# Softplus part of the scan's tail stage: the exponential moves into PSUM bank F2, with its correction and the B/C projection rescheduled around it

A Trainium2 kernel in raw Bass, reviewed for correctness before it was run.

## The reference

~~~python
import numpy as np
import jax
import jax.numpy as jnp
def _softmax(x, axis=-1):
    return jax.nn.softmax(x, axis=axis)
def _gelu(x):
    return jax.nn.gelu(x, approximate=True)
def _silu(x):
    return jax.nn.silu(x)
def _sigmoid(x):
    return jax.nn.sigmoid(x)
def _layernorm(x, axis=-1, eps=1e-05):
    m = jnp.mean(x, axis=axis, keepdims=True)
    v = jnp.var(x, axis=axis, keepdims=True)
    return (x - m) / jnp.sqrt(v + eps)
def _scatter_add(tgt, idx, src, axis=0):
    return tgt.at[idx].add(src)
def _segment_sum(src, seg, n):
    return jax.ops.segment_sum(src, seg, n)
kernel_name = 'mk_conv_preact_d2_conv_nchw512_r4_bf2af3'
def setup_inputs(seed: int=0):
    np.random.seed(seed)
    _w = jnp.asarray
    def _rec_inputs():
        import jax
        import jax.numpy as jnp
        _gk = jax.random.key(seed)
        x = -0.0003929 + 0.9999 * jax.random.normal(jax.random.fold_in(_gk, 1), (8, 128, 16, 16), jnp.float32)
        return x
    x = _rec_inputs()
    def _L0_conv_setup():
        import jax, jax.numpy as jnp
        import numpy as np
        DIM = 128
        HEADS = 8
        HEAD_DIM = DIM // HEADS
        SCALE = HEAD_DIM ** (-0.5)
        B, H, W = (8, 16, 16)
        def rotate_every_two(x):
            x1 = x[..., ::2]
            x2 = x[..., 1::2]
            return jnp.stack([-x2, x1], axis=-1).reshape(x.shape)
        def theta_shift(x, sin, cos):
            return x * cos + rotate_every_two(x) * sin
        key = jax.random.key(seed)
        ks = jax.random.split(key, 6)
        N = H * W
        x = jax.random.normal(ks[0], (B, DIM, H, W), jnp.float32)
        sin = jax.random.uniform(ks[1], (N, HEAD_DIM), jnp.float32, minval=-1.0, maxval=1.0)
        cos = jax.random.uniform(ks[2], (N, HEAD_DIM), jnp.float32, minval=-1.0, maxval=1.0)
        w_qkvo = jax.random.normal(ks[3], (4 * DIM, DIM), jnp.float32) * DIM ** (-0.5)
        b_qkvo = jnp.zeros((4 * DIM,), jnp.float32)
        w_lepe = jax.random.normal(ks[4], (DIM, 1, 5, 5), jnp.float32) * 0.1
        b_lepe = jnp.zeros((DIM,), jnp.float32)
        w_proj = jax.random.normal(ks[5], (DIM, DIM), jnp.float32) * DIM ** (-0.5)
        b_proj = jnp.zeros((DIM,), jnp.float32)
        return dict(x=x, sin=sin, cos=cos, w_qkvo=w_qkvo, b_qkvo=b_qkvo, w_lepe=w_lepe, b_lepe=b_lepe, w_proj=w_proj, b_proj=b_proj)
    _L0_conv_all = _L0_conv_setup()
    _L0_conv_in = {k: v for k, v in _L0_conv_all.items() if k in ('sin', 'cos', 'w_qkvo', 'b_qkvo', 'w_lepe', 'b_lepe', 'w_proj', 'b_proj')}
    del _L0_conv_all
    def _L1_conv_setup():
        import jax, jax.numpy as jnp
        import numpy as np
        INPUT_DIM = 128
        OUTPUT_DIM = 128
        D_STATE = 16
        D_CONV = 4
        EXPAND = 2
        D_MODEL = INPUT_DIM // 4
        D_INNER = EXPAND * D_MODEL
        DT_RANK = (D_MODEL + 15) // 16
        def layernorm(x, w, b, eps=1e-05):
            mu = jnp.mean(x, axis=-1, keepdims=True)
            var = jnp.var(x, axis=-1, keepdims=True)
            return (x - mu) * jax.lax.rsqrt(var + eps) * w + b
        def selective_scan(u, delta, A, Bm, Cm, Dp):
            N, L, d = u.shape
            s = A.shape[1]
            def step(h, inp):
                u_t, d_t, B_t, C_t = inp
                h = jnp.exp(d_t[:, :, None] * A) * h + (d_t * u_t)[:, :, None] * B_t[:, None, :]
                y = jnp.einsum('nds,ns->nd', h, C_t)
                return (h, y)
            h0 = jnp.zeros((N, d, s), u.dtype)
            xs = (u.transpose(1, 0, 2), delta.transpose(1, 0, 2), Bm.transpose(1, 0, 2), Cm.transpose(1, 0, 2))
            _, ys = jax.lax.scan(step, h0, xs)
            return ys.transpose(1, 0, 2) + u * Dp
        def mamba(xc, W_in, conv_w, conv_b, W_x, W_dt, b_dt, A_log, Dp, W_out):
            d_inner = W_in.shape[0] // 2
            d_conv = conv_w.shape[-1]
            d_state = A_log.shape[1]
            dt_rank = W_dt.shape[1]
            xz = xc @ W_in.T
            xp, z = jnp.split(xz, 2, axis=-1)
            xt = xp.transpose(0, 2, 1)
            xt = jax.lax.conv_general_dilated(xt, conv_w, window_strides=(1,), padding=[(d_conv - 1, 0)], dimension_numbers=('NCH', 'OIH', 'NCH'), feature_group_count=d_inner)
            xt = jax.nn.silu(xt + conv_b[None, :, None])
            xs = xt.transpose(0, 2, 1)
            dbl = xs @ W_x.T
            dt = dbl[..., :dt_rank]
            Bm = dbl[..., dt_rank:dt_rank + d_state]
            Cm = dbl[..., dt_rank + d_state:]
            delta = jax.nn.softplus(dt @ W_dt.T + b_dt)
            A = -jnp.exp(A_log)
            y = selective_scan(xs, delta, A, Bm, Cm, Dp)
            y = y * jax.nn.silu(z)
            return y @ W_out.T
        key = jax.random.key(seed)
        ks = jax.random.split(key, 10)
        r = lambda k, s, sc=0.02: jax.random.normal(k, s, dtype=jnp.float32) * sc
        return {'x': jax.random.normal(ks[0], (8, INPUT_DIM, 16, 16), dtype=jnp.float32), 'norm_w': jnp.ones((INPUT_DIM,), jnp.float32), 'norm_b': jnp.zeros((INPUT_DIM,), jnp.float32), 'W_in': r(ks[1], (2 * D_INNER, D_MODEL)), 'conv_w': r(ks[2], (D_INNER, 1, D_CONV), 0.1), 'conv_b': jnp.zeros((D_INNER,), jnp.float32), 'W_x': r(ks[3], (DT_RANK + 2 * D_STATE, D_INNER)), 'W_dt': r(ks[4], (D_INNER, DT_RANK), 0.1), 'b_dt': r(ks[5], (D_INNER,), 0.5), 'A_log': jnp.log(jnp.broadcast_to(jnp.arange(1, D_STATE + 1, dtype=jnp.float32), (D_INNER, D_STATE))), 'D': jnp.ones((D_INNER,), jnp.float32), 'W_out': r(ks[6], (D_MODEL, D_INNER)), 'proj_w': r(ks[7], (OUTPUT_DIM, INPUT_DIM)), 'proj_b': jnp.zeros((OUTPUT_DIM,), jnp.float32), 'skip_scale': jnp.ones((1,), jnp.float32)}
    _L1_conv_all = _L1_conv_setup()
    _L1_conv_in = {k: v for k, v in _L1_conv_all.items() if k in ('norm_w', 'norm_b', 'W_in', 'conv_w', 'conv_b', 'W_x', 'W_dt', 'b_dt', 'A_log', 'D', 'W_out', 'proj_w', 'proj_b', 'skip_scale')}
    del _L1_conv_all
    return {'x': x, 'L0_conv_sin': _L0_conv_in['sin'], 'L0_conv_cos': _L0_conv_in['cos'], 'L0_conv_w_qkvo': _L0_conv_in['w_qkvo'], 'L0_conv_b_qkvo': _L0_conv_in['b_qkvo'], 'L0_conv_w_lepe': _L0_conv_in['w_lepe'], 'L0_conv_b_lepe': _L0_conv_in['b_lepe'], 'L0_conv_w_proj': _L0_conv_in['w_proj'], 'L0_conv_b_proj': _L0_conv_in['b_proj'], 'L1_conv_norm_w': _L1_conv_in['norm_w'], 'L1_conv_norm_b': _L1_conv_in['norm_b'], 'L1_conv_W_in': _L1_conv_in['W_in'], 'L1_conv_conv_w': _L1_conv_in['conv_w'], 'L1_conv_conv_b': _L1_conv_in['conv_b'], 'L1_conv_W_x': _L1_conv_in['W_x'], 'L1_conv_W_dt': _L1_conv_in['W_dt'], 'L1_conv_b_dt': _L1_conv_in['b_dt'], 'L1_conv_A_log': _L1_conv_in['A_log'], 'L1_conv_D': _L1_conv_in['D'], 'L1_conv_W_out': _L1_conv_in['W_out'], 'L1_conv_proj_w': _L1_conv_in['proj_w'], 'L1_conv_proj_b': _L1_conv_in['proj_b'], 'L1_conv_skip_scale': _L1_conv_in['skip_scale']}
def reference(x, L0_conv_sin, L0_conv_cos, L0_conv_w_qkvo, L0_conv_b_qkvo, L0_conv_w_lepe, L0_conv_b_lepe, L0_conv_w_proj, L0_conv_b_proj, L1_conv_norm_w, L1_conv_norm_b, L1_conv_W_in, L1_conv_conv_w, L1_conv_conv_b, L1_conv_W_x, L1_conv_W_dt, L1_conv_b_dt, L1_conv_A_log, L1_conv_D, L1_conv_W_out, L1_conv_proj_w, L1_conv_proj_b, L1_conv_skip_scale):
    import jax
    import jax.numpy as jnp
    def _L0_conv_ref(x, sin, cos, w_qkvo, b_qkvo, w_lepe, b_lepe, w_proj, b_proj):
        import jax, jax.numpy as jnp
        import numpy as np
        DIM = 128
        HEADS = 8
        HEAD_DIM = DIM // HEADS
        SCALE = HEAD_DIM ** (-0.5)
        B, H, W = (8, 16, 16)
        def rotate_every_two(x):
            x1 = x[..., ::2]
            x2 = x[..., 1::2]
            return jnp.stack([-x2, x1], axis=-1).reshape(x.shape)
        def theta_shift(x, sin, cos):
            return x * cos + rotate_every_two(x) * sin
        Bx, C, Hx, Wx = x.shape
        N = Hx * Wx
        qkvo = jnp.einsum('bchw,oc->bohw', x, w_qkvo) + b_qkvo[None, :, None, None]
        qkv = qkvo[:, :3 * DIM]
        o = qkvo[:, 3 * DIM:]
        v_sp = qkv[:, 2 * DIM:3 * DIM]
        lepe = jax.lax.conv_general_dilated(v_sp, w_lepe, window_strides=(1, 1), padding=((2, 2), (2, 2)), dimension_numbers=('NCHW', 'OIHW', 'NCHW'), feature_group_count=DIM) + b_lepe[None, :, None, None]
        qkv5 = qkv.reshape(Bx, 3, HEADS, HEAD_DIM, N).transpose(1, 0, 2, 4, 3)
        q, k, v = (qkv5[0], qkv5[1], qkv5[2])
        q = jax.nn.elu(q) + 1.0
        k = jax.nn.elu(k) + 1.0
        q_mean = q.mean(axis=-2, keepdims=True)
        eff = SCALE * jnp.einsum('bnod,bntd->bnot', q_mean, k)
        eff = jax.nn.softmax(eff, axis=-1).swapaxes(-1, -2)
        k = k * eff * N
        q_rope = theta_shift(q, sin, cos)
        k_rope = theta_shift(k, sin, cos)
        z = 1.0 / (jnp.einsum('bntd,bnod->bnto', q, k.mean(axis=-2, keepdims=True)) + 1e-06)
        inv_sqrt_n = N ** (-0.5)
        kv = jnp.einsum('bntd,bnte->bnde', k_rope * inv_sqrt_n, v * inv_sqrt_n)
        res = jnp.einsum('bntd,bnde->bnte', q_rope, kv) * z
        res = res.transpose(0, 1, 3, 2).reshape(Bx, DIM, Hx, Wx)
        res = res + lepe
        out = jnp.einsum('bchw,oc->bohw', res * o, w_proj) + b_proj[None, :, None, None]
        return out
    def _L1_conv_ref(x, norm_w, norm_b, W_in, conv_w, conv_b, W_x, W_dt, b_dt, A_log, D, W_out, proj_w, proj_b, skip_scale):
        import jax, jax.numpy as jnp
        import numpy as np
        INPUT_DIM = 128
        OUTPUT_DIM = 128
        D_STATE = 16
        D_CONV = 4
        EXPAND = 2
        D_MODEL = INPUT_DIM // 4
        D_INNER = EXPAND * D_MODEL
        DT_RANK = (D_MODEL + 15) // 16
        def layernorm(x, w, b, eps=1e-05):
            mu = jnp.mean(x, axis=-1, keepdims=True)
            var = jnp.var(x, axis=-1, keepdims=True)
            return (x - mu) * jax.lax.rsqrt(var + eps) * w + b
        def selective_scan(u, delta, A, Bm, Cm, Dp):
            N, L, d = u.shape
            s = A.shape[1]
            def step(h, inp):
                u_t, d_t, B_t, C_t = inp
                h = jnp.exp(d_t[:, :, None] * A) * h + (d_t * u_t)[:, :, None] * B_t[:, None, :]
                y = jnp.einsum('nds,ns->nd', h, C_t)
                return (h, y)
            h0 = jnp.zeros((N, d, s), u.dtype)
            xs = (u.transpose(1, 0, 2), delta.transpose(1, 0, 2), Bm.transpose(1, 0, 2), Cm.transpose(1, 0, 2))
            _, ys = jax.lax.scan(step, h0, xs)
            return ys.transpose(1, 0, 2) + u * Dp
        def mamba(xc, W_in, conv_w, conv_b, W_x, W_dt, b_dt, A_log, Dp, W_out):
            d_inner = W_in.shape[0] // 2
            d_conv = conv_w.shape[-1]
            d_state = A_log.shape[1]
            dt_rank = W_dt.shape[1]
            xz = xc @ W_in.T
            xp, z = jnp.split(xz, 2, axis=-1)
            xt = xp.transpose(0, 2, 1)
            xt = jax.lax.conv_general_dilated(xt, conv_w, window_strides=(1,), padding=[(d_conv - 1, 0)], dimension_numbers=('NCH', 'OIH', 'NCH'), feature_group_count=d_inner)
            xt = jax.nn.silu(xt + conv_b[None, :, None])
            xs = xt.transpose(0, 2, 1)
            dbl = xs @ W_x.T
            dt = dbl[..., :dt_rank]
            Bm = dbl[..., dt_rank:dt_rank + d_state]
            Cm = dbl[..., dt_rank + d_state:]
            delta = jax.nn.softplus(dt @ W_dt.T + b_dt)
            A = -jnp.exp(A_log)
            y = selective_scan(xs, delta, A, Bm, Cm, Dp)
            y = y * jax.nn.silu(z)
            return y @ W_out.T
        B, C, H, W = x.shape
        L = H * W
        xf = x.reshape(B, C, L).transpose(0, 2, 1)
        xn = layernorm(xf, norm_w, norm_b)
        c4 = C // 4
        ch = jnp.stack(jnp.split(xn, 4, axis=2), axis=0)
        ch = ch.reshape(4 * B, L, c4)
        y = mamba(ch, W_in, conv_w, conv_b, W_x, W_dt, b_dt, A_log, D, W_out)
        y = y + skip_scale * ch
        y = y.reshape(4, B, L, c4).transpose(1, 2, 0, 3).reshape(B, L, C)
        y = layernorm(y, norm_w, norm_b)
        y = y @ proj_w.T + proj_b
        out = y.transpose(0, 2, 1).reshape(B, proj_w.shape[0], H, W)
        return out
    def _gn(v, G=32, eps=1e-05):
        B_, C_, H_, W_ = v.shape
        g = v.reshape(B_, G, C_ // G, H_, W_)
        m = jnp.mean(g, axis=(2, 3, 4), keepdims=True)
        s = jnp.var(g, axis=(2, 3, 4), keepdims=True)
        return ((g - m) / jnp.sqrt(s + eps)).reshape(v.shape)
    def _ln_c(v, eps=1e-06):
        m = jnp.mean(v, axis=1, keepdims=True)
        s = jnp.var(v, axis=1, keepdims=True)
        return (v - m) / jnp.sqrt(s + eps)
    def _ln_t(v, eps=1e-05):
        m = jnp.mean(v, axis=-1, keepdims=True)
        s = jnp.var(v, axis=-1, keepdims=True)
        return (v - m) / jnp.sqrt(s + eps)
    def _to_tokens(v):
        B_, C_, H_, W_ = v.shape
        return v.reshape(B_, C_, H_ * W_).transpose(0, 2, 1)
    def _from_tokens(t, like):
        B_, C_, H_, W_ = like.shape
        return t.transpose(0, 2, 1).reshape(B_, C_, H_, W_)
    x = x + _L0_conv_ref(_gn(x), L0_conv_sin, L0_conv_cos, L0_conv_w_qkvo, L0_conv_b_qkvo, L0_conv_w_lepe, L0_conv_b_lepe, L0_conv_w_proj, L0_conv_b_proj)
    x = x + _L1_conv_ref(_gn(x), L1_conv_norm_w, L1_conv_norm_b, L1_conv_W_in, L1_conv_conv_w, L1_conv_conv_b, L1_conv_W_x, L1_conv_W_dt, L1_conv_b_dt, L1_conv_A_log, L1_conv_D, L1_conv_W_out, L1_conv_proj_w, L1_conv_proj_b, L1_conv_skip_scale)
    return x
_drawn_inputs = setup_inputs
def setup_inputs(seed=0):
    import zlib
    import numpy as np
    out = dict(_drawn_inputs(seed))
    spreads = {'L0_conv_b_qkvo': (0.0, 0.1),
     'L0_conv_b_lepe': (0.0, 0.1),
     'L0_conv_b_proj': (0.0, 0.1),
     'L1_conv_norm_w': (1.0, 0.2),
     'L1_conv_norm_b': (0.0, 0.1),
     'L1_conv_conv_b': (0.0, 0.8),
     'L1_conv_D': (1.0, 0.6),
     'L1_conv_proj_b': (0.0, 0.1)}
    factors = {'L1_conv_W_in': 8.0,
     'L1_conv_conv_w': 8.0,
     'L1_conv_W_x': 8.0,
     'L1_conv_W_dt': 8.0,
     'L1_conv_b_dt': 8.0,
     'L1_conv_A_log': 8.0,
     'L1_conv_W_out': 8.0}
    for name, (base, spread) in spreads.items():
        noise = np.random.default_rng([zlib.crc32(name.encode()), seed]).standard_normal(out[name].shape)
        drawn = base * np.exp(spread * noise) if base else spread * noise
        out[name] = jnp.asarray(drawn.astype(out[name].dtype))
    for name, factor in factors.items():
        out[name] = (out[name] * factor).astype(out[name].dtype)
    return out
~~~

## The kernel before

This version passed the check below.

Parts that the change does not touch are left out, as marked.

~~~python
from contextlib import ExitStack
import concourse.bass as bass
from concourse import mybir
F32 = mybir.dt.float32
BF16 = mybir.dt.bfloat16
ALU = mybir.AluOpType
ACT = mybir.ActivationFunctionType
AX_X = mybir.AxisListType.X
P = 128
B, C, H, W = 8, 128, 16, 16
T = H * W
HEADS, HD = 8, 16
Q, CM = 4, 32
DI, DS, DCONV, DTR = 64, 16, 4, 2
GROUPS, DD = 8, 8
KS, PAD = 5, 2
WP = W + 2 * PAD
PATCH = ((0, 0), (0, 1), (0, 3), (1, 3))
PLACES = ((0, 0), (0, 1), (1, -1), (1, 1), (2, 0), (3, -1), (3, 1), (4, 0))
ROUNDS = len(PLACES)
SHIFTS = [y * WP + x for y, x in PATCH]
GN_EPS = LN_EPS = 1e-5
LOADS = 4
# ... lines 24 to 34 left out
CC, CC_COLS = columns([("group", P), ("eps", 1), ("ident", P), ("head", P), ("headq", P), ("rot", P), ("groupsum", P),
                       ("center", P), ("mean", P), ("half", P), ("zeps", 1), ("pick", 4 * P), ("place", P),
                       ("ident32", CM)])
def block_kernel(nc, x, w0, w1, cc, out):
    with ExitStack() as ctx:
        def sb(name, shape, dt=F32):
            return ctx.enter_context(nc.sbuf_tensor(name, shape, dt))
        sems = {}
        def S(name):
            if name not in sems:
                sems[name] = ctx.enter_context(nc.semaphore(name))
            return sems[name]
        X = sb("X", [P, B, T])
        W0s, W1s, CCs = sb("W0s", [P, W0_COLS]), sb("W1s", [P, W1_COLS]), sb("CCs", [P, CC_COLS])
        gst, gmv, gin = sb("gst", [P, B, 6]), sb("gmv", [P, B, 2]), sb("gin", [P, B, 2])
        gavg, gnv, gln, grs, gsq = (sb(n, [P, B, w]) for n, w in
                                    (("gavg", 2), ("gnv", 1), ("gln", 1), ("grs", 1), ("gsq", 1)))
        wpatch = sb("wpatch", [P, Q * ROUNDS, CM])
        wtap = sb("wtap", [P, DI])
        wdt = sb("wdt", [P, P])
        negA0, negA = sb("negA0", [P, GROUPS]), sb("negA", [P, GROUPS])
        bout = sb("bout", [P, 1])
        cwout = sb("cwout", [P, 2, P])
        dsel = sb("dsel", [P, 4, CM])
        xg0, e_qk, r_qk = sb("xg0", [P, T]), sb("e_qk", [P, 2, T]), sb("r_qk", [P, 2, T])
        QK, kraw = sb("QK", [P, 2, T]), sb("kraw", [P, T])
        qsum, Mq, nmx, Ex, sumE, rE, ksum, Mk = (sb(n, [P, w]) for n, w in (
            ("qsum", 1), ("Mq", P), ("nmx", 1), ("Ex", T), ("sumE", 1), ("rE", 1), ("ksum", 1), ("Mk", P)))
        vS, oS = sb("vS", [P, T]), [sb(f"oS_{j}", [P, T]) for j in range(2)]
        vpad = sb("vpad", [P, WP * WP + SHIFTS[-1]])
        V4 = sb("V4", [P, Q, WP * WP])
        t1, t2 = sb("t1", [P, 2, T]), sb("t2", [P, 2, T])
        QKR = [sb(f"QKR_{j}", [P, 2, T]) for j in range(2)]
        lz, zS = sb("lz", [P, T]), [sb(f"zS_{j}", [P, T]) for j in range(2)]
        KVT, KVM = sb("KVT", [P, 4, P]), [sb(f"KVM_{j}", [P, P]) for j in range(2)]
        u1, u2, u3 = sb("u1", [P, T]), sb("u2", [P, T]), sb("u3", [P, T])
        x1sq, gi, ga, nv, lnv, rs = (sb(n, [P, w]) for n, w in (
            ("x1sq", T), ("gi", 2), ("ga", 2), ("nv", 1), ("lnv", 1), ("rs", 1)))
        xg, sq, lr, rr, xl = (sb(n, [P, T]) for n in ("xg", "sq", "lr", "rr", "xl"))
        XN = [sb(f"XN_{j}", [P, DCONV - 1 + T]) for j in range(2)]
        XN4 = sb("XN4", [P, Q, T])
        xk = [sb(f"xk_{j}", [P, T]) for j in range(2)]
        xs = [sb(f"xs_{j}", [P, 2, T]) for j in range(2)]
        zs = [sb(f"zs_{j}", [P, 2, T]) for j in range(2)]
        ab, rl, em, lnu, um1, cor, dl1 = (sb(n, [P, 2 * T]) for n in ("ab", "rl", "em", "lnu", "um1", "cor", "dl1"))
        delta = sb("delta", [P, 2 * T])
        du = [sb(f"du_{j}", [P, 2 * T]) for j in range(2)]
        dlt = [sb(f"dlt_{k}", [P, 4, T]) for k in range(LOADS)]
        bc = sb("bc", [2 * 2 * DS, 2 * T])
        Bs = [sb(f"Bs_{j}", [P, 2, 2 * T]) for j in range(2)]
        Cs = [sb(f"Cs_{j}", [P, 2, 2 * T]) for j in range(2)]
        dec = [sb(f"dec_{j}", [P, 4, T]) for j in range(4)]
        hst = [sb(f"hst_{j}", [P, 4 * T]) for j in range(4)]
        y2 = sb("y2", [P, 2, T])
        sq2, lr2, rr2, xl2 = (sb(n, [P, T]) for n in ("sq2", "lr2", "rr2", "xl2"))
        F0, F1, F2, Y = (ctx.enter_context(nc.psum_tensor(n, [P, 512], F32)) for n in ("F0", "F1", "F2", "Y"))
        DU = ctx.enter_context(nc.psum_tensor("DU", [P, 2, 2, 2 * T], F32))
        def flat(ap):
            return ap.rearrange("p a t -> p (a t)")
        def wt(name, i=0, n=None, rows=P):
            for tile, table in ((W0s, W0), (W1s, W1), (CCs, CC)):
                if name in table:
                    a, w = table[name]
                    n = w if n is None else n
                    return tile[0:rows, a + i:a + i + n]
        def wait(eng, name, count):
            if not isinstance(count, int) or count > 0:
                eng.wait_ge(S(name), count)
        def begin(chain, b, j, at=0):
            steps = chain(b, j)
            return [steps, at + next(steps, IDLE), at]
        def segment(works, s):
            for work in works:
                while work[1] == s:
                    work[1] = work[2] + next(work[0], IDLE)
        def periods(eng, chains, start, unit, finish):
            weights, front, mid, tail, back = chains
            def run(works, last):
                for s in range(last):
                    segment(works, s)
            def period(b, j, ahead=3, behind=True):
# ... lines 116 to 139 left out
        SIDES = 4
        SEGMENTS = SIDES * GROUPS
        IDLE = 100 * SEGMENTS
        PROLOGUE = ((18, 48, 88), (48, 88), (90,), (29,))
        LAG = 1
        LEAD = 2
        v_dram = nc.dram_tensor("v_scratch", [P, WP * WP + SHIFTS[-1]], F32).ap()
        xn_dram = nc.dram_tensor("xn_scratch", [P, DCONV - 1 + T], F32).ap()
        delta_dram = nc.dram_tensor("delta_scratch", [2, DI, 2, 2 * T], F32).ap()
        bc_dram = nc.dram_tensor("bc_scratch", [2, DS, 2 * 2 * T], F32).ap()
        x_dram = x.rearrange("b c h w -> c b (h w)")
        out_dram = out.rearrange("b c h w -> c b (h w)")
        block = ctx.enter_context(nc.Block())
        @block.sync
        def _(sp):
            sp.dma_start(X[:, 0:1, :], x_dram[:, 0:1, :]).then_inc(S("x0_loaded"), 16)
            cc_first = CC["ident"][0]
            sp.dma_start(CCs[:, 0:cc_first], cc[:, 0:cc_first]).then_inc(S("group_loaded"), 16)
            cc_split = CC["pick"][0]
            sp.dma_start(CCs[:, cc_first:cc_split], cc[:, cc_first:cc_split]).then_inc(S("cc_loaded"), 16)
            sp.dma_start(X[:, 1:, :], x_dram[:, 1:, :]).then_inc(S("x_loaded"), 16)
            sp.dma_start(CCs[:, cc_split:], cc[:, cc_split:]).then_inc(S("w1_loaded"), 16)
            sp.dma_start(W1s[:], w1).then_inc(S("w1_loaded"), 16)
            def front(b, j):
                yield 11
                sp.wait_ge(S("vpad_ready"), b + 1)
                sp.dma_start(v_dram, vpad[:]).then_inc(S("v_out"), 16)
                yield 20
                sp.wait_ge(S("v_out"), 16 * (b + 1))
                for n, off in enumerate(SHIFTS):
                    sp.dma_start(V4[CM * n:CM * n + CM, :, :],
                                 v_dram[:, off:off + WP * WP].rearrange("(q c) n -> c q n", q=Q)).then_inc(
                                     S("v_shifted"), 16)
            def mid(b, j):
                yield 24
                sp.wait_ge(S("xn_ready"), b + 1)
                sp.dma_start(xn_dram, XN[j][:]).then_inc(S("xn_out"), 16)
                yield 24
                sp.wait_ge(S("xn_out"), 16 * (b + 1))
                for k in range(DCONV):
                    sp.dma_start(XN4[CM * k:CM * k + CM, :, :],
                                 xn_dram[:, k:k + T].rearrange("(q c) t -> c q t", q=Q)).then_inc(S("xn_shifted"), 16)
            def tail(b, j):
                yield 7
                sp.wait_ge(S("bc_ready"), b + 1)
                sp.dma_start(bc_dram.rearrange("w s (h n) -> h (w s) n", h=2), bc[:]).then_inc(S("bc_out"), 16)
                yield 11
                sp.wait_ge(S("bc_out"), 16 * (b + 1))
                for which, copies in enumerate((Bs[j], Cs[j])):
                    sp.dma_start(flat(copies[:]), bc_dram[which].unsqueeze(1).broadcast_to(
                        [DS, DD, 2 * 2 * T])).then_inc(S("bc_copied"), 16)
                yield 14
                sp.wait_ge(S("delta_ready"), b + 1)
                wait(sp, "decay_ready", GROUPS * (b - 1))
                for half in range(2):
                    sp.dma_start(delta_dram[j, :, half, :], delta[DI * half:DI * half + DI, :]).then_inc(
                        S("delta_out"), 16)
            def back(b, j):
                yield 31
                sp.wait_ge(S("f2_read"), b + 2)
                sp.dma_start(out_dram[:, bass.ds(b, 1), :], X[:, bass.ds(b, 1), :]).then_inc(S("stored"), 16)
            def load_delta(b, j, g):
                if g == 0:
                    sp.wait_ge(S("delta_out"), 16 * 2 * (b + 1))
                wait(sp, "decay_ready", GROUPS * b + g - LOADS + 1)
                rows = delta_dram[j, DD * g:DD * g + DD].rearrange("d h n -> d (h n)")
                sp.dma_start(flat(dlt[g % LOADS][:]), rows.unsqueeze(0).broadcast_to([DS, DD, 4 * T])).then_inc(
                    S(f"delta_copied_{g % LOADS}"), 16)
            def start():
                for g in range(LOADS):
                    load_delta(0, 0, g)
            def unit(b, j, g, side, more):
                side()
                side()
                if g + LOADS < GROUPS:
                    load_delta(b, j, g + LOADS)
                elif more:
                    load_delta(b + 1, 1 - j, g + LOADS - GROUPS)
                side()
                side()
# ... lines 220 to 224 left out
        def _(pe):
# ... lines 226 to 235 left out
            def weights(b, j):
                yield 3
                averages(1, 1, B, F2)
                yield 9
                pe.wait_ge(S("gavg_ready"), 2)
                pe.wait_ge(S("w0_loaded"), 16)
                pe.wait_ge(S("w1_loaded"), 32)
                mm(F2[:, 0:P], wt("wdt_in", rows=DTR), wt("wdt_out", rows=DTR), start=True, stop=True)
                mm(F2[:, P:P + 1], wt("pw"), wt("lnb"), start=True, stop=True)
                for kg in range(2):
                    last = mm(F2[:, T + P * kg:T + P * kg + P], wt("wout", P * kg, P), wt("center"),
                              start=True, stop=True)
                last.then_inc(S("wprod_done"), 1)
# ... lines 249 to 300 left out
                pe.wait_ge(S("kvm_ready"), b + 1)
                pe.wait_ge(S("rope_ready"), b + 1)
                mm(F1[:, T:2 * T], KVM[j][:], QKR[j][:, 0, :], start=True, stop=True).then_inc(S("res_done"), 1)
                yield 12
                pe.wait_ge(S("u3_ready"), b + 1)
                mm(F1[:, 0:T], wt("wproj"), u3[:], start=True, stop=True).then_inc(S("proj_done"), 1)
                yield 15
                pe.wait_ge(S("gi_ready"), b + 1)
                mm(F1[:, T:T + 2], wt("groupsum"), gi[:], start=True, stop=True).then_inc(S("g2_done"), 1)
                yield 19
                pe.wait_ge(S("xg_ready"), b + 1)
                mm(F1[:, 0:T], wt("center"), xg[:], start=True, stop=True).then_inc(S("xc_done"), 1)
                yield 20
                pe.wait_ge(S("sq_ready"), b + 1)
                mm(F1[:, T:2 * T], wt("mean"), sq[:], start=True, stop=True).then_inc(S("var_done"), 1)
            def quarters(half):
                return XN4[:].rearrange("p (a h) t -> p a h t", h=2)[:, :, half, :]
            def tail(b, j):
                yield 4
                pe.wait_ge(S("xn_shifted"), 16 * DCONV * (b + 1))
                wait(pe, "bc_ready", b)
                wait(pe, "f2_read", max(1, b - 1) if isinstance(b, int) else b - 1)
                for half in range(2):
                    last = mm(F2[DI * half:DI * half + DI, :], wtap[:], quarters(half), start=True, stop=True)
                last.then_inc(S("xp_done"), 1)
                yield 5
                pe.wait_ge(S("xs_ready"), b + 1)
                for kg in range(2):
                    for i in range(Q):
                        half, qq = divmod(i, 2)
                        last = mm(F2[CM * i:CM * i + CM, T * kg:T * kg + T], wt("wz", CM * kg, CM),
                                  XN4[:, 2 * qq + half, :], start=True, stop=True)
                last.then_inc(S("z_done"), 1)
                yield 6
                pe.wait_ge(S("zs_ready"), b + 1)
                mm(F2[:], wdt[:], flat(xs[j][:]), start=True, stop=True).then_inc(S("dt_done"), 1)
                yield 7
                pe.wait_ge(S("abs_ready"), b + 1)
                mm(F2[0:2 * 2 * DS, :], wt("wBC"), flat(xs[j][:]), start=True, stop=True).then_inc(S("bc_done"), 1)
            def back(b, j):
                yield 16
                pe.wait_ge(S("y2_ready"), b + 1)
                pe.wait_ge(S("xk_ready"), b + 1)
                pe.wait_ge(S("f2_read"), b + 1)
                pe.wait_ge(S("bc_ready"), min(b + 3, B) if isinstance(b, int) else b + 3)
                for kg in range(2):
                    mm(F2[:, 0:T], cwout[:, kg, :], y2[:, kg, :], start=(kg == 0), stop=False)
                mm(F2[:, 0:T], wt("center"), xk[j][:], start=False, stop=True).then_inc(S("xc2_done"), 1)
                yield 24
                pe.wait_ge(S("sq2_ready"), b + 1)
                mm(F2[:, T:2 * T], wt("mean"), sq2[:], start=True, stop=True).then_inc(S("var2_done"), 1)
                yield 28
                pe.wait_ge(S("xl2_ready"), b + 1)
                mm(F2[:, 0:T], wt("pw"), xl2[:], start=True, stop=True).then_inc(S("proj2_done"), 1)
            def broadcast_du(u, j, g):
                wait(pe, "h_ready", u - 1)
                kg, s4 = divmod(g, 4)
                for half in range(2):
                    p0 = DI * half + CM * kg
                    last = mm(DU[:, g % 2, half, :], wt("pick", P * s4, P)[p0:p0 + CM], du[j][p0:p0 + CM, :],
                              start=True, stop=True)
                last.then_inc(S("du_bc"), 1)
            def collect(b, j, g):
                pe.wait_ge(S("hc_ready"), GROUPS * b + g + 1)
                if g == 0:
                    wait(pe, "y2_ready", b)
                kg = g // 4
                if g % 4 == 0:
                    for i in range(Q):
                        half, qq = divmod(i, 2)
                        mm(Y[CM * i:CM * i + CM, T * kg:T * kg + T], dsel[:, 2 * half + kg, :], xs[j][:, qq, :],
                           start=True, stop=False)
                for i in range(Q):
                    last = mm(Y[CM * i:CM * i + CM, T * kg:T * kg + T], wt("place", CM * (g % 4), CM),
# ... lines 375 to 400 left out
        def _(act):
# ... lines 402 to 413 left out
            def deviations(k, lo, hi):
                act.wait_ge(S("gnv_ready"), k + 1)
                af(gln[:, lo:hi, :], gnv[:, lo:hi, :], ACT.Ln, bias=wt("eps"), scale=-1.0).then_inc(S("gln_ready"), 1)
                act.wait_ge(S("gln_ready"), k + 1)
                af(grs[:, lo:hi, :], gln[:, lo:hi, :], ACT.Exp, scale=-0.5).then_inc(S("grs_ready"), 1)
            def front(b, j):
                yield 2
                act.wait_ge(S("qk_done"), b + 1)
                for i in range(2):
                    bias, src = wt("bqkvo", i, 1), F0[:, T * i:T * i + T]
                    af(e_qk[:, i, :], src, ACT.Exp, bias=bias)
                    af(r_qk[:, i, :], src, ACT.Relu, bias=bias).then_inc(S("qk_act"), 1)
                yield 8
                act.wait_ge(S("q_ready"), b + 1)
                af(Mq[:], wt("headq"), ACT.Copy, scale=qsum[:]).then_inc(S("mq_ready"), 1)
                yield 10
                act.wait_ge(S("vo_done"), b + 1)
                wait(act, "lepe_done", b)
                af(vpad[:, 0:WP * WP].rearrange("p (h w) -> p h w", h=WP)[:, PAD:PAD + H, PAD:PAD + W],
                   F0[:, 0:T].rearrange("p (h w) -> p h w", h=H),
                   ACT.Identity, bias=wt("bqkvo", 2, 1)).then_inc(S("vpad_ready"), 1)
                yield 10
                af(vS[:], F0[:, 0:T], ACT.Identity, bias=wt("bqkvo", 2, 1))
                yield 10
                wait(act, "u3_ready", b - 1)
                af(oS[j][:], F0[:, T:2 * T], ACT.Identity, bias=wt("bqkvo", 3, 1)).then_inc(S("o_ready"), 1)
                yield 14
                act.wait_ge(S("nmx_ready"), b + 1)
                af(Ex[:], F0[:, 0:T], ACT.Exp, bias=nmx[:], accum_out=sumE[:]).then_inc(S("exp_eff"), 1)
                yield 17
                act.wait_ge(S("kk_ready"), b + 1)
                af(Mk[:], wt("head"), ACT.Copy, scale=ksum[:]).then_inc(S("mk_ready"), 1)
                yield 20
                act.wait_ge(S("den_done"), b + 1)
                wait(act, "u1_ready", b - 1)
                af(lz[:], F0[:, 0:T], ACT.Ln, bias=wt("zeps")).then_inc(S("lz_ready"), 1)
                yield 28
                act.wait_ge(S("lz_ready"), b + 1)
                af(zS[j][:], lz[:], ACT.Exp, scale=-1.0).then_inc(S("zS_ready"), 1)
                yield 28
                act.wait_ge(S("kvT_done"), b + 1)
                nc.scalar.copy(flat(KVT[:]), F0[:]).then_inc(S("kvT_ready"), 1)
            def mid(b, j):
# ... lines 457 to 460 left out
                yield 16
                act.wait_ge(S("nv_ready"), b + 1)
                af(lnv[:], nv[:], ACT.Ln, bias=wt("eps"), scale=-1.0).then_inc(S("lnv_ready"), 1)
                yield 16
                act.wait_ge(S("lnv_ready"), b + 1)
                af(rs[:], lnv[:], ACT.Exp, scale=-0.5).then_inc(S("rs_ready"), 1)
                yield 18
                act.wait_ge(S("xc_done"), b + 1)
                af(sq[:], F1[:, 0:T], ACT.Square).then_inc(S("sq_ready"), 1)
                yield 20
                act.wait_ge(S("var_done"), b + 1)
                af(lr[:], F1[:, T:2 * T], ACT.Ln, bias=wt("eps")).then_inc(S("lr_ready"), 1)
                yield 20
                act.wait_ge(S("lr_ready"), b + 1)
                af(rr[:], lr[:], ACT.Exp, scale=-0.5).then_inc(S("rr_ready"), 1)
                yield 23
                act.wait_ge(S("xl_ready"), b + 1)
                wait(act, "z_done", b)
                wait(act, "xk_ready", b - 1)
                af(XN[j][:, DCONV - 1:], xl[:], ACT.Identity, bias=wt("lnb")).then_inc(S("xn_ready"), 1)
            def tail(b, j):
                yield 4
                act.wait_ge(S("xp_done"), b + 1)
                wait(act, "y_summed", GROUPS * (b - 1))
                af(flat(xs[j][:]), F2[:], ACT.Silu, bias=wt("convb")).then_inc(S("xs_ready"), 1)
                act.wait_ge(S("z_done"), b + 1)
                wait(act, "y2_ready", b - 1)
                af(flat(zs[j][:]), F2[:], ACT.Silu).then_inc(S("zs_ready"), 1)
                nc.scalar.preload_act_table_set("natural_log_exp_and_others")
                yield 4
                act.wait_ge(S("dt_done"), b + 1)
                wait(act, "delta_ready", b)
                af(rl[:], F2[:], ACT.Relu, bias=wt("bdt"))
                af(ab[:], F2[:], ACT.Abs, bias=wt("bdt")).then_inc(S("abs_ready"), 1)
                yield 4
                act.wait_ge(S("abs_ready"), b + 1)
                wait(act, "cor_ready", b)
                af(em[:], ab[:], ACT.Exp, scale=-1.0).then_inc(S("em_ready"), 1)
                yield 5
                act.wait_ge(S("em_ready"), b + 1)
                wait(act, "dl1_ready", b)
                af(lnu[:], em[:], ACT.Ln, bias=1.0).then_inc(S("lnu_ready"), 1)
                yield 6
                act.wait_ge(S("bc_done"), b + 1)
                wait(act, "bc_copied", 16 * 2 * b)
                wait(act, "hc_ready", GROUPS * (b - 1))
                nc.scalar.copy(bc[:], F2[0:2 * 2 * DS, :]).then_inc(S("bc_ready"), 1)
                yield 16
                wait(act, "xc2_done", b - 1)
                af(xk[j][:], XN[j][:, DCONV - 1:], ACT.Copy, scale=wt("skip")).then_inc(S("xk_ready"), 1)
            def back(b, j):
                yield 23
                act.wait_ge(S("xc2_done"), b + 1)
                af(sq2[:], F2[:, 0:T], ACT.Square).then_inc(S("sq2_ready"), 1)
                yield 25
                act.wait_ge(S("var2_done"), b + 1)
                af(lr2[:], F2[:, T:2 * T], ACT.Ln, bias=wt("eps")).then_inc(S("lr2_ready"), 1)
                yield 25
                act.wait_ge(S("lr2_ready"), b + 1)
                af(rr2[:], lr2[:], ACT.Exp, scale=-0.5).then_inc(S("rr2_ready"), 1)
            def decay(b, g):
                wait(act, "h_ready", GROUPS * b + g - 3)
                act.wait_ge(S(f"delta_copied_{g % LOADS}"), 16 * (GROUPS // LOADS * b + g // LOADS + 1))
                af(dec[g % 4][:, :, 1:T], dlt[g % LOADS][:, :, 1:T], ACT.Exp, scale=negA[:, g:g + 1]).then_inc(
                    S("decay_ready"), 1)
            def start():
                act.wait_ge(S("negA_ready"), 1)
                for g in range(LEAD):
                    decay(0, g)
            def unit(b, j, g, side, more):
                side()
                side()
                if g + LEAD < GROUPS:
                    decay(b, g + LEAD)
                elif more:
                    decay(b + 1, g + LEAD - GROUPS)
                side()
                side()
            def weights(b, j):
                yield 10
                deviations(1, 1, B)
                yield 23
                act.wait_ge(S("w0_loaded"), 16)
                act.wait_ge(S("w1_loaded"), 32)
                af(negA0[:], wt("alog"), ACT.Exp).then_inc(S("expA"), 1)
            setup()
            periods(act, (weights, front, mid, tail, back), start, unit, lambda: None)
        @block.gpsimd
        def _(pool):
            tt = nc.gpsimd.tensor_tensor
            nc.gpsimd.memset(vpad[:], 0.0).then_inc(S("vpad_zero"), 1)
            for j in range(2):
                nc.gpsimd.memset(XN[j][:, 0:DCONV - 1], 0.0).then_inc(S("borders_zero"), 1)
            for tile in dec:
                nc.gpsimd.memset(tile[:, :, 0:1], 0.0).then_inc(S("borders_zero"), 1)
            pool.wait_ge(S("w0_loaded"), 16)
            def front(b, j):
                yield 20
                pool.wait_ge(S("kk_ready"), b + 1)
                tt(t1[:], QK[:], wt("cos").unsqueeze(1).broadcast_to([P, 2, T]), ALU.mult).then_inc(S("t1_ready"), 1)
                yield 22
                pool.wait_ge(S("t1_ready"), b + 1)
                pool.wait_ge(S("t2_ready"), b + 1)
                wait(pool, "res_done", b - 1)
                tt(QKR[j][:], t1[:], t2[:], ALU.add).then_inc(S("rope_ready"), 1)
            def mid(b, j):
                yield 10
                pool.wait_ge(S("u2_ready"), b + 1)
                pool.wait_ge(S("o_ready"), b + 1)
                tt(u3[:], u2[:], oS[j][:], ALU.mult).then_inc(S("u3_ready"), 1)
            def tail(b, j):
                yield 8
                pool.wait_ge(S("um1_ready"), b + 1)
                tt(cor[:], um1[:], em[:], ALU.subtract).then_inc(S("cor_ready"), 1)
                pool.wait_ge(S("cor_ready"), b + 1)
                pool.wait_ge(S("lnu_ready"), b + 1)
                tt(dl1[:], lnu[:], cor[:], ALU.subtract).then_inc(S("dl1_ready"), 1)
                yield 12
                pool.wait_ge(S("dl1_ready"), b + 1)
                wait(pool, "delta_out", 16 * 2 * b)
                tt(delta[:], dl1[:], rl[:], ALU.add).then_inc(S("delta_ready"), 1)
                pool.wait_ge(S("delta_ready"), b + 1)
                wait(pool, "du_bc", GROUPS * (b - 1))
                tt(du[j][:], delta[:], flat(xs[j][:]), ALU.mult).then_inc(S("du_ready"), 1)
            def back(b, j):
                yield from ()
            def unit(b, j, g, side, more):
                side()
                side()
                u = GROUPS * b + g
                pool.wait_ge(S("h_ready"), u + 1)
                if g == 0:
                    pool.wait_ge(S("bc_copied"), 16 * 2 * (b + 1))
                tt(hst[g % 4][:], hst[g % 4][:], flat(Cs[j][:]), ALU.mult).then_inc(S("hc_ready"), 1)
                side()
                side()
            def weights(b, j):
                yield from ()
            periods(pool, (weights, front, mid, tail, back), lambda: None, unit, lambda: None)
        @block.vector
        def _(dve):
            v = nc.vector
            def setup():
                statistics(0, 0, 1, F0)
                dve.wait_ge(S("cc_loaded"), 16)
                dve.wait_ge(S("borders_zero"), 6)
            def statistics(k, lo, hi, bank):
                for b in range(lo, hi):
                    dve.wait_ge(S(("x0_loaded", "x_loaded")[k]), 16)
                    v.bn_stats(gst[:, b, :], X[:, b, :]).then_inc(S("gst_ready"), 1)
# ... lines 611 to 617 left out
                dve.wait_ge(S("gsq_ready"), 2 * k + 1)
                v.tensor_tensor(gin[:, lo:hi, 1:2], gsq[:, lo:hi, :], gmv[:, lo:hi, 1:2], ALU.add).then_inc(
                    S("gin_ready"), 1)
                dve.wait_ge(S("gavg_done"), k + 1)
# ... lines 622 to 626 left out
                dve.wait_ge(S("gsq_ready"), 2 * k + 2)
                v.tensor_tensor(gnv[:, lo:hi, :], gsq[:, lo:hi, :], gavg[:, lo:hi, 1:2], ALU.subtract).then_inc(
                    S("gnv_ready"), 1)
            def weights(b, j):
                yield 0
                statistics(1, 1, B, F2)
                yield 8
                dve.wait_ge(S("w0_loaded"), 16)
# ... lines 635 to 642 left out
                dve.wait_ge(S("wprod_done"), 1)
                v.tensor_tensor(wdt[:], F2[:, 0:P], wt("half"), ALU.mult)
                v.tensor_copy(flat(cwout[:]), F2[:, T:2 * T])
                v.tensor_tensor(bout[:], F2[:, P:P + 1], wt("pb"), ALU.add).then_inc(S("f2_read"), 1)
                yield 24
                dve.wait_ge(S("expA"), 1)
                v.tensor_scalar(negA[:], negA0[:], -1.0, None, ALU.mult).then_inc(S("negA_ready"), 1)
            def front(b, j):
# ... lines 651 to 653 left out
                v.tensor_scalar(xg0[:].unsqueeze(1), X[:, bass.ds(b, 1), :], gavg[:, bass.ds(b, 1), 0:1],
                                grs[:, bass.ds(b, 1), :], ALU.subtract, ALU.mult).then_inc(S("xg0_ready"), 1)
                yield 5
                dve.wait_ge(S("qk_act"), 2 * b + 2)
                v.scalar_tensor_tensor(out=QK[:, 0, :], in0=e_qk[:, 0, :], scalar=1.0, in1=r_qk[:, 0, :],
                                       op0=ALU.min, op1=ALU.add, accum_out=qsum[:]).then_inc(S("q_ready"), 1)
                yield 5
                v.scalar_tensor_tensor(out=kraw[:], in0=e_qk[:, 1, :], scalar=1.0, in1=r_qk[:, 1, :],
                                       op0=ALU.min, op1=ALU.add).then_inc(S("k_ready"), 1)
                yield 14
                dve.wait_ge(S("eff_done"), b + 1)
# ... lines 665 to 678 left out
                yield 31
                dve.wait_ge(S("kv_done"), b + 1)
                wait(dve, "res_done", b - 1)
                v.tensor_tensor(KVM[j][:], F0[:, 0:P], wt("head"), ALU.mult).then_inc(S("kvm_ready"), 1)
            def mid(b, j):
                yield 10
                dve.wait_ge(S("res_done"), b + 1)
                dve.wait_ge(S("zS_ready"), b + 1)
                v.tensor_tensor(u1[:], F1[:, T:2 * T], zS[j][:], ALU.mult).then_inc(S("u1_ready"), 1)
                yield 11
                dve.wait_ge(S("lepe_done"), b + 1)
                dve.wait_ge(S("u1_ready"), b + 1)
                v.scalar_tensor_tensor(out=u2[:], in0=F1[:, 0:T], scalar=wt("blepe"), in1=u1[:],
                                       op0=ALU.add, op1=ALU.add).then_inc(S("u2_ready"), 1)
                yield 14
                dve.wait_ge(S("proj_done"), b + 1)
                xb = X[:, bass.ds(b, 1), :]
                v.scalar_tensor_tensor(out=xb, in0=F1[:, 0:T].unsqueeze(1), scalar=wt("bproj"), in1=xb,
                                       op0=ALU.add, op1=ALU.add, accum_out=gi[:, 0:1]).then_inc(S("x1_ready"), 1)
                yield 17
                dve.wait_ge(S("g2_done"), b + 1)
                v.tensor_copy(ga[:], F1[:, T:T + 2]).then_inc(S("ga_ready"), 1)
                yield 17
                dve.wait_ge(S("ga_ready"), b + 1)
                v.scalar_tensor_tensor(out=nv[:], in0=ga[:, 0:1], scalar=ga[:, 0:1], in1=ga[:, 1:2],
                                       op0=ALU.mult, op1=ALU.subtract).then_inc(S("nv_ready"), 1)
                yield 19
                dve.wait_ge(S("rs_ready"), b + 1)
                wait(dve, "xc_done", b)
                v.tensor_scalar(xg[:].unsqueeze(1), X[:, bass.ds(b, 1), :], ga[:, 0:1], rs[:], ALU.subtract,
                                ALU.mult).then_inc(S("xg_ready"), 1)
                yield 22
                dve.wait_ge(S("rr_ready"), b + 1)
                v.scalar_tensor_tensor(out=xl[:], in0=F1[:, 0:T], scalar=wt("lnw"), in1=rr[:],
                                       op0=ALU.mult, op1=ALU.mult).then_inc(S("xl_ready"), 1)
            def tail(b, j):
                yield 5
                dve.wait_ge(S("em_ready"), b + 1)
                wait(dve, "cor_ready", b)
                v.tensor_scalar(um1[:], em[:], 1.0, -1.0, ALU.add, ALU.add).then_inc(S("um1_ready"), 1)
            def back(b, j):
                yield 4
                dve.wait_ge(S("y_summed"), GROUPS * (b + 1))
                v.tensor_tensor(flat(y2[:]), Y[:], flat(zs[j][:]), ALU.mult).then_inc(S("y2_ready"), 1)
                yield 27
                dve.wait_ge(S("rr2_ready"), b + 1)
                v.scalar_tensor_tensor(out=xl2[:], in0=F2[:, 0:T], scalar=wt("lnw"), in1=rr2[:],
                                       op0=ALU.mult, op1=ALU.mult).then_inc(S("xl2_ready"), 1)
                yield 31
                dve.wait_ge(S("proj2_done"), b + 1)
                xb = X[:, bass.ds(b, 1), :]
                v.scalar_tensor_tensor(out=xb, in0=F2[:, 0:T].unsqueeze(1), scalar=bout[:], in1=xb,
                                       op0=ALU.add, op1=ALU.add).then_inc(S("f2_read"), 1)
            def unit(b, j, g, side, more):
                u = GROUPS * b + g
                steps = flat(DU[:, g % 2])
                dve.wait_ge(S("du_bc"), u + 1)
                if g == 0:
                    dve.wait_ge(S("bc_copied"), 16 * 2 * (b + 1))
                v.tensor_tensor(steps, steps, flat(Bs[j][:]), ALU.mult).then_inc(S("b_ready"), 1)
                side()
                side()
                dve.wait_ge(S("b_ready"), u + 1)
                dve.wait_ge(S("decay_ready"), u + 1)
                wait(dve, "y_summed", u - 3)
                v.tensor_tensor_scan(hst[g % 4][:], flat(dec[g % 4][:]), steps, 0.0,
                                     ALU.mult, ALU.add).then_inc(S("h_ready"), 1)
                side()
                side()
            setup()
            periods(dve, (weights, front, mid, tail, back), lambda: None, unit, lambda: None)
def kernel(**inputs):
    import numpy as np
    import concourse.bacc as bacc
    from concourse.bass_utils import run_bass_kernel_spmd as run
    a = {k: np.asarray(v) for k, v in inputs.items()}
# ... lines 755 to 765 left out
    for n, (py, px) in enumerate(PLACES):
        for k, (y, x) in enumerate(PATCH):
            tap = (py + y, px + x)
            if tap not in placed and 0 <= min(tap) and max(tap) < KS:
                placed.add(tap)
                wlepe[k, :, :, n] = a["L0_conv_w_lepe"][:, 0, tap[0], tap[1]].reshape(Q, CM).T
    wlepe = wlepe.reshape(P, Q * ROUNDS)
    w0 = pack(W0, W0_COLS, {
# ... lines 774 to 776 left out
        "cos": np.tile(a["L0_conv_cos"].T, (HEADS, 1)), "sin": np.tile(a["L0_conv_sin"].T, (HEADS, 1))})
# ... lines 778 to 790 left out
    w1 = pack(W1, W1_COLS, {
        "lnw": col(a["L1_conv_norm_w"]), "lnb": col(a["L1_conv_norm_b"]), "wxp": np.tile(W_in[:DI].T, (DCONV, 1)),
# ... lines 793 to 821 left out
    for name, v in (("x", a["x"]), ("w0", w0), ("w1", w1), ("cc", cc)):
        arrays[name] = np.ascontiguousarray(v)
        args.append(nc.dram_tensor(name, v.shape, mybir.dt.from_np(v.dtype), kind="ExternalInput").ap())
    out = nc.dram_tensor("out", (B, C, H, W), F32, kind="ExternalOutput").ap()
# ... lines 826 to 829 left out
~~~

## The change

The change drops the SBUF tile `em` and has ScalarE write exp(-|x|) straight back into F2, where the dt projection was. ScalarE forms `um1` = 1 + e and `lnu` = ln(1 + e) from F2, and VectorE forms the rounding correction `cor` in one fused instruction. GpSimd loses one elementwise operation per batch. The B/C projection, which reuses F2, now waits for the last readers of the exponential, and its copy-out and store move to later segments.

~~~diff
--- before.py
+++ after.py
@@ -75,9 +75,9 @@
         XN4 = sb("XN4", [P, Q, T])
         xk = [sb(f"xk_{j}", [P, T]) for j in range(2)]
         xs = [sb(f"xs_{j}", [P, 2, T]) for j in range(2)]
         zs = [sb(f"zs_{j}", [P, 2, T]) for j in range(2)]
-        ab, rl, em, lnu, um1, cor, dl1 = (sb(n, [P, 2 * T]) for n in ("ab", "rl", "em", "lnu", "um1", "cor", "dl1"))
+        ab, rl, lnu, um1, cor, dl1 = (sb(n, [P, 2 * T]) for n in ("ab", "rl", "lnu", "um1", "cor", "dl1"))
         delta = sb("delta", [P, 2 * T])
         du = [sb(f"du_{j}", [P, 2 * T]) for j in range(2)]
         dlt = [sb(f"dlt_{k}", [P, 4, T]) for k in range(LOADS)]
         bc = sb("bc", [2 * 2 * DS, 2 * T])
@@ -179,9 +179,9 @@
                 for k in range(DCONV):
                     sp.dma_start(XN4[CM * k:CM * k + CM, :, :],
                                  xn_dram[:, k:k + T].rearrange("(q c) t -> c q t", q=Q)).then_inc(S("xn_shifted"), 16)
             def tail(b, j):
-                yield 7
+                yield 9
                 sp.wait_ge(S("bc_ready"), b + 1)
                 sp.dma_start(bc_dram.rearrange("w s (h n) -> h (w s) n", h=2), bc[:]).then_inc(S("bc_out"), 16)
                 yield 11
                 sp.wait_ge(S("bc_out"), 16 * (b + 1))
@@ -333,10 +333,11 @@
                 last.then_inc(S("z_done"), 1)
                 yield 6
                 pe.wait_ge(S("zs_ready"), b + 1)
                 mm(F2[:], wdt[:], flat(xs[j][:]), start=True, stop=True).then_inc(S("dt_done"), 1)
-                yield 7
-                pe.wait_ge(S("abs_ready"), b + 1)
+                yield 8
+                pe.wait_ge(S("lnu_ready"), b + 1)
+                pe.wait_ge(S("cor_ready"), b + 1)
                 mm(F2[0:2 * 2 * DS, :], wt("wBC"), flat(xs[j][:]), start=True, stop=True).then_inc(S("bc_done"), 1)
             def back(b, j):
                 yield 16
                 pe.wait_ge(S("y2_ready"), b + 1)
@@ -493,15 +494,17 @@
                 af(rl[:], F2[:], ACT.Relu, bias=wt("bdt"))
                 af(ab[:], F2[:], ACT.Abs, bias=wt("bdt")).then_inc(S("abs_ready"), 1)
                 yield 4
                 act.wait_ge(S("abs_ready"), b + 1)
-                wait(act, "cor_ready", b)
-                af(em[:], ab[:], ACT.Exp, scale=-1.0).then_inc(S("em_ready"), 1)
+                af(F2[:], ab[:], ACT.Exp, scale=-1.0).then_inc(S("em_ready"), 1)
                 yield 5
                 act.wait_ge(S("em_ready"), b + 1)
+                wait(act, "cor_ready", b)
+                af(um1[:], F2[:], ACT.Identity, bias=1.0).then_inc(S("um1_ready"), 1)
+                yield 5
                 wait(act, "dl1_ready", b)
-                af(lnu[:], em[:], ACT.Ln, bias=1.0).then_inc(S("lnu_ready"), 1)
-                yield 6
+                af(lnu[:], F2[:], ACT.Ln, bias=1.0).then_inc(S("lnu_ready"), 1)
+                yield 8
                 act.wait_ge(S("bc_done"), b + 1)
                 wait(act, "bc_copied", 16 * 2 * b)
                 wait(act, "hc_ready", GROUPS * (b - 1))
                 nc.scalar.copy(bc[:], F2[0:2 * 2 * DS, :]).then_inc(S("bc_ready"), 1)
@@ -569,10 +572,8 @@
                 pool.wait_ge(S("o_ready"), b + 1)
                 tt(u3[:], u2[:], oS[j][:], ALU.mult).then_inc(S("u3_ready"), 1)
             def tail(b, j):
                 yield 8
-                pool.wait_ge(S("um1_ready"), b + 1)
-                tt(cor[:], um1[:], em[:], ALU.subtract).then_inc(S("cor_ready"), 1)
                 pool.wait_ge(S("cor_ready"), b + 1)
                 pool.wait_ge(S("lnu_ready"), b + 1)
                 tt(dl1[:], lnu[:], cor[:], ALU.subtract).then_inc(S("dl1_ready"), 1)
                 yield 12
@@ -711,12 +712,13 @@
                 dve.wait_ge(S("rr_ready"), b + 1)
                 v.scalar_tensor_tensor(out=xl[:], in0=F1[:, 0:T], scalar=wt("lnw"), in1=rr[:],
                                        op0=ALU.mult, op1=ALU.mult).then_inc(S("xl_ready"), 1)
             def tail(b, j):
-                yield 5
-                dve.wait_ge(S("em_ready"), b + 1)
-                wait(dve, "cor_ready", b)
-                v.tensor_scalar(um1[:], em[:], 1.0, -1.0, ALU.add, ALU.add).then_inc(S("um1_ready"), 1)
+                yield 6
+                dve.wait_ge(S("um1_ready"), b + 1)
+                wait(dve, "dl1_ready", b)
+                v.scalar_tensor_tensor(out=cor[:], in0=um1[:], scalar=1.0, in1=F2[:],
+                                       op0=ALU.subtract, op1=ALU.subtract).then_inc(S("cor_ready"), 1)
             def back(b, j):
                 yield 4
                 dve.wait_ge(S("y_summed"), GROUPS * (b + 1))
                 v.tensor_tensor(flat(y2[:]), Y[:], flat(zs[j][:]), ALU.mult).then_inc(S("y2_ready"), 1)
~~~

## The check

The check is the build for the chip, then a run in the instruction-level simulator with its race detector on. The run must end, and the outputs must be finite and agree with the reference within bounds. The ways it can end:

A. it passes
B. a data race: two accesses to the same memory (SBUF, PSUM or DRAM) that nothing orders, a PSUM bank conflict among them
C. a semaphore race: a wait that different increments can meet, or an increment or clear that is not ordered with a wait and can change what the wait sees
D. deadlock or hang: instructions wait on each other for ever, whether the build finds the cycle, the simulator stops, or the run times out
E. NaN or inf turns up in an output or on the way
F. wrong values: finite, but they differ from the reference by more than the check allows
G. a read of memory that was never written or still holds another tile's data, or an access out of bounds
H. the build refuses the kernel: no space, an operand or instruction that the hardware rules do not allow, or a check of the builder such as low-precision accumulation
I. the chip stops the program with an error

## The review, before the run

**F2, written in place.** `af(F2[:], ab[:], ACT.Exp, scale=-1.0)` waits for `abs_ready` at b+1. Abs follows Relu on ScalarE, so both reads of the dt result are over. `dt_done` was waited earlier, so TensorE's write is ordered too. The output is fp32, 512 columns, one bank. Safe.

**F2, readers of the exponential.** There are three:
- `um1` on ScalarE waits for `em_ready`.
- `cor` on VectorE waits for `um1_ready` at b+1, so it follows the Exp write transitively.
- `lnu` on ScalarE comes right after `um1` in the same segment and waits only for `dl1_ready` at b, which is the previous batch.

Every read-after-write is covered. Nothing orders `af(lnu[:], F2[:], ACT.Ln, bias=1.0)` against `v.scalar_tensor_tensor(out=cor[:], in0=um1[:], scalar=1.0, in1=F2[:], ...)`. Once `um1` completes, ScalarE may issue Ln, and the same completion releases VectorE. Both read all 128 partitions and all 512 columns of one bank.

The segment numbers 5 and 6 place instructions only inside each engine's own stream. The `decay_ready` wait before VectorE's segment 6 does not help: scan u=1 needs count 8b+2, and that decay is issued before ScalarE reaches segment 5.

The PSUM page of the Trainium skill says two engines on one bank and quadrant collide even when both only read. The data are not at odds, so a detector that looks only for a write in each pair would stay silent. One that models the bank would report it. In the visible old code, ScalarE and VectorE reads of one bank are separated by a semaphore chain, for example `xc_done`, `sq_ready`, `var_done`, `rr_ready` on F1. This pair deserves the least trust.

**F2, next writers.** The B/C matmul waits for both `lnu_ready` and `cor_ready` at b+1, so it cannot overwrite live data. `tail` of the next batch waits for `bc_ready` at b. `back` waits for `bc_ready` at `min(b + 3, B)`. Both now stand behind all readers. Safe.

**SBUF reuse.**
- `um1`: ScalarE waits for `cor_ready` at b, its only reader.
- `cor`: VectorE waits for `dl1_ready` at b.
- `lnu`: ScalarE waits for `dl1_ready` at b.
- `ab`: written and read on ScalarE, with `em_ready` in between.
- `em`: no visible use is left.

**Semaphore counts.** `em_ready`, `um1_ready`, `cor_ready`, `lnu_ready` and `dl1_ready` each rise once per batch, from one instruction. `um1_ready` moves wholly to ScalarE and `cor_ready` wholly to VectorE. The waits are b+1 for this batch and b for the previous one.

**Progress.** The order is ScalarE 4 (Exp), which needs TensorE 6 (dt), then ScalarE 5, VectorE 6, TensorE 8, ScalarE 8, Sync 9. VectorE's wait now sits after scan 1 instead of before it, which only loosens it. ScalarE reaches decay 3 before it blocks on `bc_done`. GpSimd at segment 8 needs only VectorE 6 and ScalarE 5. With `tail` started at 90 in the prologue the same order holds: 94, 95, 96, 98, 99. No cycle found.

**Numerics and operand rules.** `cor` is ((1+e) − 1) − e, as before, with the same rounding of 1+e. e lies in [0, 1], so Ln sees values in [1, 2]. The fused VectorE instruction has one PSUM input and one SBUF input. Its operand order matches the existing `nv` line. Exp and Ln share the preloaded set, and an immediate bias of 1.0 was already used. Bs and Cs are still loaded before the next period's unit 0, which waits for `bc_copied`.

Everything except the Ln and `cor` pair closes. The forecast depends on whether the detector counts two reads of one bank; the hazard is real on the chip and no line prevents it.

A 0.36, B 0.57, C 0.01, D 0.02, E 0.01, F 0.01, G 0.005, H 0.01, I 0.005

Forecast: B

## The result

The version failed with a data race.

~~~text
PsumBankConflict: PSUM bank conflict (core 0): DVE READ(F2) and the earlier Activation READ(F2) both use PSUM bank 2, partitions 0-31, and nothing orders them: the earlier instruction is Activation instruction #51 and engine DVE is only synchronized with Activation instructions through #50. Two engines may not access one 2048-byte PSUM bank within the same 32-partition quadrant at the same time, reads included and whether or not their bytes overlap (here partitions 0-127 on Activation and 0-127 on DVE): the bank is one single-ported RAM per partition and the hardware does not arbitrate. On trn2 the NEFF runs to completion and NRT reports TRAINIUM_NC_ERROR_TYPE_PSUM_COLLISION (NRT_EXEC_COMPLETED_WITH_ERR, code 1004), a colliding read can return corrupted data and a colliding Activation or DVE write is mostly dropped; measured for every pairing of a PE write, an Activation read or write and a DVE read or write in one block, clean across quadrants and across banks. Order the two with a semaphore wait, or put them on different banks. (neuron-cc's scheduler fences such pairs, in a pass concourse does not run; Tile serializes the accesses to each PSUM bank.)
Prior Instruction I-1620 : ACT Activation out=[dt.float32@lnu_set:[[512, 128], [1, 512]]] in=[dt.float32@F2_set:[[512, 128], [1, 512]], 1, 1, 0] func=ActivationFunctionType.Ln  update:S[lnu_ready]++1
Current Instruction I-2587 : DVE TensorScalarPtr wait:S[um1_ready]>=1 out=[dt.float32@cor_set:[[512, 128], [1, 512]]] in=[dt.float32@um1_set:[[512, 128], [1, 512]], 1, dt.float32@F2_set:[[512, 128], [1, 512]]] op0=AluOpType.subtract reverse0=False op1=AluOpType.subtract reverse1=False apply_transpose=False is_tensor_scalar_addr=False is_scalar_tensor_tensor=True is_tensor_tensor_scan=False negate_second_output=False  update:S[cor_ready]++1
~~~

## The repair

A later version passed the same check. Against the failing version:

~~~diff
--- before.py
+++ after.py
@@ -493,19 +493,19 @@
                 wait(act, "delta_ready", b)
                 af(rl[:], F2[:], ACT.Relu, bias=wt("bdt"))
                 af(ab[:], F2[:], ACT.Abs, bias=wt("bdt")).then_inc(S("abs_ready"), 1)
                 yield 4
                 act.wait_ge(S("abs_ready"), b + 1)
                 af(F2[:], ab[:], ACT.Exp, scale=-1.0).then_inc(S("em_ready"), 1)
                 yield 5
                 act.wait_ge(S("em_ready"), b + 1)
                 wait(act, "cor_ready", b)
-                af(um1[:], F2[:], ACT.Identity, bias=1.0).then_inc(S("um1_ready"), 1)
+                af(um1[:], F2[:], ACT.Identity, bias=1.0)
                 yield 5
                 wait(act, "dl1_ready", b)
                 af(lnu[:], F2[:], ACT.Ln, bias=1.0).then_inc(S("lnu_ready"), 1)
                 yield 8
                 act.wait_ge(S("bc_done"), b + 1)
                 wait(act, "bc_copied", 16 * 2 * b)
                 wait(act, "hc_ready", GROUPS * (b - 1))
                 nc.scalar.copy(bc[:], F2[0:2 * 2 * DS, :]).then_inc(S("bc_ready"), 1)
                 yield 16
@@ -708,19 +708,19 @@
                 wait(dve, "xc_done", b)
                 v.tensor_scalar(xg[:].unsqueeze(1), X[:, bass.ds(b, 1), :], ga[:, 0:1], rs[:], ALU.subtract,
                                 ALU.mult).then_inc(S("xg_ready"), 1)
                 yield 22
                 dve.wait_ge(S("rr_ready"), b + 1)
                 v.scalar_tensor_tensor(out=xl[:], in0=F1[:, 0:T], scalar=wt("lnw"), in1=rr[:],
                                        op0=ALU.mult, op1=ALU.mult).then_inc(S("xl_ready"), 1)
             def tail(b, j):
                 yield 6
-                dve.wait_ge(S("um1_ready"), b + 1)
+                dve.wait_ge(S("lnu_ready"), b + 1)
                 wait(dve, "dl1_ready", b)
                 v.scalar_tensor_tensor(out=cor[:], in0=um1[:], scalar=1.0, in1=F2[:],
                                        op0=ALU.subtract, op1=ALU.subtract).then_inc(S("cor_ready"), 1)
             def back(b, j):
                 yield 4
                 dve.wait_ge(S("y_summed"), GROUPS * (b + 1))
                 v.tensor_tensor(flat(y2[:]), Y[:], flat(zs[j][:]), ALU.mult).then_inc(S("y2_ready"), 1)
                 yield 27
                 dve.wait_ge(S("rr2_ready"), b + 1)
~~~

## Which parts matter

Each of these was run through the same check:

- only the part of the repair at lines 502 to 502 (from `af(um1[:], F2[:], ACT.Identity, bias=1.0).then_inc(S("um1_ready"), 1)`) of the failing version: deadlocked ("DeadlockException: Deadlock detected! / simulate(): machine quiescent with 15 timeline(s) still parked — deadlock: /   core 0 I-1624: parked on SemWait { wait: SyncWait { sync_type: semaphore, id: 167, ant_name: Some("bc_done"), wait_mode: sem_ge_imm, wait_value: Some(1), wait_reg: None }, receive_overhead_ns: 8 }")
- only the part of the repair at lines 717 to 717 (from `dve.wait_ge(S("um1_ready"), b + 1)`) of the failing version: passed the check

## Why

**The fault.** The change moves the exponential from the SBUF tile `em` into PSUM bank F2. In the old code ScalarE's Ln and VectorE's `um1` both read `em` after `em_ready`. Nothing ordered those two reads, and that version passed. The same shape of concurrent reading is kept, but the shared data now lie in one PSUM bank.

ScalarE's stream holds these lines, one after the other in segment 5:

- `af(um1[:], F2[:], ACT.Identity, bias=1.0).then_inc(S("um1_ready"), 1)`
- `wait(act, "dl1_ready", b)`
- `af(lnu[:], F2[:], ACT.Ln, bias=1.0).then_inc(S("lnu_ready"), 1)`

VectorE waits on `dve.wait_ge(S("um1_ready"), b + 1)` and then computes `cor` with `in1=F2[:]`. The completion of `um1` is therefore what releases VectorE, and ScalarE goes straight on to Ln. The only wait between the two ScalarE instructions concerns the previous batch. At b = 0 its count is 0, so the `wait` helper emits nothing.

**The message.** The tool names the Ln as Activation instruction #51 and says VectorE is synchronized only through #50. That fits `um1` being #50, although the tool does not name #50. The VectorE instruction waits for `S[um1_ready]>=1`, so b + 1 = 1 and this is the first batch. Both instructions cover partitions 0-127 of bank 2. Both are reads, and the tool counts them as a conflict.

**The repair.** The line that removes the fault is `dve.wait_ge(S("lnu_ready"), b + 1)` in place of the `um1_ready` wait. `lnu_ready` rises when Ln completes, so VectorE's read of F2 begins after ScalarE's last read of the exponential. `um1` stands before Ln in ScalarE's stream, so the later signal covers the data in `um1` as well. The run with only this line passed. It is a cure: it adds a real ordering between the two accesses and hides nothing from the checker.

The other part drops the increment of `um1_ready`. Once VectorE waits on `lnu_ready`, no visible line waits on `um1_ready`, so this is tidying.

Applied alone it deadlocked. In code order, VectorE reaches its `um1_ready` wait before `cor`, and no visible line increments that semaphore any more. TensorE reaches `pe.wait_ge(S("cor_ready"), b + 1)` before the matmul that increments `bc_done`. ScalarE reaches `act.wait_ge(S("bc_done"), b + 1)` after Ln. So ScalarE waits for TensorE, TensorE waits for VectorE, and VectorE waits for an increment that never comes. The excerpt shows only the `bc_done` wait at value 1. The other links are read from the code.

The fused `cor`, the in-place Exp into F2, the two waits before the B/C matmul and the moved segment numbers are unchanged in the passing version. None of them had to be undone, although the Exp into F2 and the fused `cor` that reads F2 are what bring the two reads into one bank.

**Not settled.** The runs do not show how long the two reads would overlap. Nor do they show what the added serialization costs in time. Ordering the pair the other way, with Ln waiting for `cor_ready`, was not run.

## On a chip

It would do harm wherever the two reads overlap in time. The PSUM page of the Trainium skill reports that ScalarE and VectorE reads of one bank and quadrant raise `PSUM_COLLISION` on trn2, that the run ends with status 1004, and that colliding reads mostly return wrong data. The completion of `um1` releases VectorE's read, and Ln stands next in ScalarE's stream, so overlap is possible, but this kernel's chip behaviour was not run.

## The review in hindsight

The forecast was B, and the pair named as least trustworthy is the pair in the tool's message. The deciding step was to list all three readers of the exponential in F2 and then ask what orders the readers among themselves, after every read-after-write had already closed. The review found that `um1`'s completion releases VectorE while ScalarE goes on to Ln. It also saw that the `dl1_ready` wait belongs to the previous batch, and that segment numbers order nothing across engines.

It left 0.36 on a pass because it was unsure whether the detector counts two reads of one bank. The hazard itself was never in doubt.

One comparison would have sharpened the case. The old code let Ln and `um1` read `em` without ordering each other, which was harmless in SBUF. The change carried that arrangement over to a PSUM bank. The review instead compared with ordered reads of F1. The remark about scan u=1 and count 8b+2 concerns the steady loop, while the message fell on the first batch. It does not affect the conclusion.

## What to carry to other kernels

When an intermediate moves from SBUF to PSUM, list its readers on every engine again. Two reads on different engines that were free to run together in SBUF need an order between them once they share a bank and quadrant. A semaphore raised by an instruction does not cover the next instruction on the same engine, so check that the wait covers each access to the bank that could overlap. Before removing a semaphore's increment, check that no wait still needs it: here the removal alone deadlocked.
